# A change to a kernel

A Trainium2 kernel in raw Bass. Each change is traced through the code before it is run; then its result is given, and at the end why.

## The inputs

From the reference program:

~~~python
kernel_name = 'mk_adaln_ffn_d2_seqx_r4_35e4f6'
~~~

The reference program's inputs, by name, type and shape:

~~~text
x: float32 [8, 256, 1024]
itok_B_1_14: int32 [8]
itok_B_1_7: int32 [8]
L0_cond_weight: float32 [16, 1024, 1024]
L0_ffn_gamma: float32 [1024]
L0_ffn_beta: float32 [1024]
L0_ffn_w1: float32 [1024, 1024]
L0_ffn_b1: float32 [1024]
L0_ffn_w3: float32 [1024, 1024]
L0_ffn_b3: float32 [1024]
L1_cond_weight: float32 [1024, 1024]
L1_cond_bias: float32 [1024]
L1_cond_lora_a_weights: float32 [8, 16, 1024]
L1_cond_lora_b_weights: float32 [8, 1024, 16]
L1_cond_scaling_factors: float32 [8]
L1_ffn_W_res: float32 [16, 1024]
L1_ffn_W_pre: float32 [4, 1024]
L1_ffn_W_post: float32 [4, 1024]
L1_ffn_H_res_base: float32 [4, 4]
L1_ffn_H_pre_base: float32 [4]
L1_ffn_H_post_base: float32 [4]
L1_ffn_gate: float32 [1]
L1_ffn_W_branch: float32 [256, 256]
~~~

## The kernel

This version passes the check below. Parts that the changes do not touch are left out, as marked.

~~~python
from contextlib import ExitStack
import concourse.bass as bass
from concourse import mybir
F32 = mybir.dt.float32
F32R = mybir.dt.float32r
BF16 = mybir.dt.bfloat16
I32 = mybir.dt.int32
ALU = mybir.AluOpType
ACT = mybir.ActivationFunctionType
AX = mybir.AxisListType
P = 128
LN_EPS = 1e-5
# ... lines 13 to 18 left out
def adaln_ffn(nc, x_tok, x_tr, cond_w, ids_cond, ids_lora, gamma, beta, w1, b1, w3, b3, base_w, base_w_nat,
              lora_a, lora_bt, lora_b_nat, bias_row, bias_col, scaling, head_w, head_base, gate, branch_w, out):
    NB, _, NTOK, D = x_tok.shape
    KC = D // P
    PAIRS = KC // 2
    S = NTOK * P
    NT = NB * NTOK
    H2 = D // 2
    NA, RANK = lora_bt.shape[0], lora_bt.shape[1]
    NS = 4
    C = D // NS
    NH = head_w.shape[2]
    NR = NS * NS
    LO, LZ = 2 * 32, 3 * 32
    VC = 32
# ... lines 34 to 39 stand in the diff
    y_dram = nc.dram_tensor("y_scratch", (NT, P, D), F32).ap()
    sw_dram = nc.dram_tensor("wscale_scratch", (2, KC, P), F32).ap()
    c_dram = nc.dram_tensor("lorahead_scratch", (NA, RANK, NH), F32).ap()
    cb_dram = nc.dram_tensor("biashead_scratch", (1, NH), F32).ap()
    def wait(eng, sem, n):
        if isinstance(n, int) and n <= 0:
            return
        eng.wait_ge(sem, n)
    with ExitStack() as ctx:
        def sb_in(c, name, shape, dt):
            return c.enter_context(nc.sbuf_tensor(name, shape, dt))
        part_w = ctx.enter_context(ExitStack())
        w_hi = [sb_in(part_w, f"w_hi{i}", [P, 2, D], F32R) for i in range(PAIRS)]
        w_lo = [sb_in(part_w, f"w_lo{i}", [P, 2, D], F32R) for i in range(PAIRS)]
        rest = ctx.enter_context(ExitStack())
        def sb(name, shape, dt):
            return sb_in(rest, name, shape, dt)
        def sem(name):
# ... lines 58 to 64 stand in the diff
        zall = sb("zall", [P, NT, NH], F32)
        hbase = sb("hbase", [P, NH], F32)
        ids = sb("ids", [1, 2, NB], I32)
        gate_c = sb("gate_c", [P, 4], F32)
        round_c = sb("round_c", [P, 2], F32)
# ... lines 70 to 78 stand in the diff
        V_GAMMA, V_BETA, V_SW1, V_B1, V_SW3, V_B3 = range(6)
        hbuf = [sa(f"hbuf{t}", [P, D], F32) for t in range(NTOK)]
        gbuf = [sa(f"gbuf{t}", [P, D], F32) for t in range(NTOK)]
        x1buf = [sa(f"x1buf{t}", [P, D], F32) for t in range(NTOK)]
        xres = sa("xres", [P, NTOK, D], F32)
# ... lines 84 to 91 left out
        ST = len(stage)
# ... lines 93 to 95 left out
        part_a.close()
        estage = sb("estage", [LZ, D + NH], F32)
        es = sb("es", [P, D + NH], F32R)
        e_scale = sb("e_scale", [LZ, 1], F32)
        ls = sb("ls", [P, S], F32R)
# ... lines 101 to 121 stand in the diff
        ka = [sb(f"ka{i}", [P, HG, NS], F32) for i in range(2)]
        kb = [sb(f"kb{i}", [P, HG, NS], F32) for i in range(2)]
        hres = [sb(f"hres{g}", [P, GROUP, NS, NS], F32) for g in range(2)]
# ... lines 125 to 131 stand in the diff
        part_w.close()
        ny = [sb_in(ctx, f"ny{i}", [P, D], F32) for i in range(GROUP)]
        nr = [sb_in(ctx, f"nr{i}", [P, D], F32) for i in range(GROUP)]
        hflat = [h[:, :, :, :].rearrange("p t i j -> p (t i j)") for h in hres]
        vec_ld, ids_ld, ones_set = sem("vec_ld"), sem("ids_ld"), sem("ones_set")
        id_zero, id_set = sem("id_zero"), sem("id_set")
        misc_ld, wb_split, b_set, b_ld = sem("misc_ld"), sem("wb_split"), sem("b_set"), sem("b_ld")
        st_ld = [sem(f"st_ld{i}") for i in range(ST)]
        st_max, st_inv, st_q, st_T, st_ev = sem("st_max"), sem("st_inv"), sem("st_q"), sem("st_T"), sem("st_ev")
# ... lines 141 to 147 stand in the diff
        t3_done, e3_done, m3_done, o3_done = sem("t3_done"), sem("e3_done"), sem("m3_done"), sem("o3_done")
        g_pre, g_act, g_step = sem("g_pre"), sem("g_act"), sem("g_step")
        xr_ld, xb3_done, x1_done = sem("xr_ld"), sem("xb3_done"), sem("x1_done")
        x1_st = [sem(f"x1_st{t}") for t in range(NTOK)]
        x1n_ld = [sem(f"x1n_ld{t}") for t in range(NTOK)]
        xt_done, xh_done, xl_done = sem("xt_done"), sem("xh_done"), sem("xl_done")
        a_ld, a_hi, a_lo, e_ld, e_hi, e_lo = sem("a_ld"), sem("a_hi"), sem("a_lo"), sem("e_ld"), sem("e_hi"), sem("e_lo")
        ll_done, f_done, ls_done = sem("ll_done"), sem("f_done"), sem("ls_done")
        l1_done, lg_done, y_ev, ss_done = sem("l1_done"), sem("lg_done"), sem("y_ev"), sem("ss_done")
        hd_step, hd_sqrt, hd_exp, xp_step = sem("hd_step"), sem("hd_sqrt"), sem("hd_exp"), sem("xp_step")
        xpT_done, xph_done, xpl_done, br_done = sem("xpT_done"), sem("xph_done"), sem("xpl_done"), sem("br_done")
        xrb_ld, rr_done = sem("xrb_ld"), sem("rr_done")
# ... lines 160 to 169 left out
        gate_step, gate_exp = sem("gate_step"), sem("gate_exp")
# ... lines 171 to 180 left out
        @block.sync
        def _(sp):
# ... lines 183 to 200 stand in the diff
                elif m >= ST:
                    sp.wait_ge(v_mm, m - ST + 1 - NW)
                src = (w1, w3, base_w_nat)[m // KC]
                sp.dma_start(stage[m % ST], src[m % KC]).then_inc(st_ld[m % ST], 16)
            def load_xres(s):
                wait(sp, x1_done, NTOK * s)
                sp.dma_start(xres[:, :, :], x_tok[bass.ds(s, 1), :, :, :].rearrange("a p t n -> (a p) t n")).then_inc(xr_ld, 16)
            def store_x1(s, t):
                sp.wait_ge(x1_done, NTOK * s + t + 1)
                sp.dma_start(x1_dram[bass.ds(NTOK * s + t, 1), :, :].rearrange("a p n -> (a p) n"),
                             x1buf[t][:, :]).then_inc(x1_st[t], 16)
# ... lines 212 to 224 left out
            sp.wait_ge(v_mm, KC)
            load_xres(0)
            load_w(2, 0)
            load_w(2, 1)
            sp.wait_ge(c_sb, 2)
# ... lines 230 to 262 stand in the diff
                a = sp.value_load(ids[0:1, 1, bass.ds(b, 1)], min_val=0, max_val=NA - 1)
                wait(sp, a_lo, b)
                sp.dma_start(a_st[:, :, :], lora_a[bass.ds(a, 1), :, :, :].rearrange("a p c r -> (a p) c r")).then_inc(a_ld, 16)
                wait(sp, e_lo, b)
                for r in (0, 32, 64):
                    sp.dma_start(estage[r:r + RANK, 0:D], lora_bt[bass.ds(a, 1), :, :].rearrange("a r n -> (a r) n")).then_inc(e_ld, 16)
                    sp.dma_start(estage[r:r + RANK, D:D + NH], c_dram[bass.ds(a, 1), :, :].rearrange("a r n -> (a r) n")).then_inc(e_ld, 16)
                    sp.dma_start(e_scale[r:r + RANK, :], scaling[bass.ds(a, 1), :].to_broadcast([RANK, 1])).then_inc(e_ld, 16)
            def load_xr(b):
                for t in range(NTOK):
                    wait(sp, r_st[t], 16 * b)
                    sp.dma_start(xr[t][:, :], x1_dram[bass.ds(NTOK * b + t, 1), :, :].rearrange("a p n -> (a p) n")
                                 ).then_inc(xrb_ld, 16)
# ... lines 276 to 285 left out
            def step_b(b, first=False, last=False):
                if not first:
                    store_y(b - 1)
                if not last:
                    for t in range(NTOK):
                        load_x1n(b + 1, t)
                    load_lora(b + 1)
# ... lines 293 to 307 stand in the diff
            def load_mix(j):
                i = j % MIX
                sp.dma_start(my[i], y_dram[j]).then_inc(my_ld[i], 16)
# ... lines 311 to 313 left out
                sp.dma_start(nr[i][:, :], r_dram[GROUP + i]).then_inc(n_ld[i], 16)
# ... lines 315 to 321 stand in the diff
            for i in range(GROUP - NTOK):
# ... lines 323 to 344 left out
            for i in range(MIX):
                sp.wait_ge(o_st[i], GROUP // MIX * 16)
            sp.wait_ge(n_st, 16 * GROUP)
        @block.gpsimd
        def _(pool):
            nc.gpsimd.memset(ident[:, :], 0.0).then_inc(id_zero, 1)
# ... lines 351 to 381 stand in the diff
                                        ALU.subtract).then_inc(a_lo, 1)
            with pool.Fori(0, NB) as b:
# ... lines 384 to 396 stand in the diff
                    act.wait_ge(st_T, 2 * m + h + 1)
                    nc.scalar.activation(wq[:, 4 * h:4 * h + 4, (m % KC) * P:(m % KC + 1) * P],
                                         PS[:, T_BANK + h, :].rearrange("p (c n) -> p c n", c=4),
# ... lines 400 to 409 stand in the diff
                    act.dma_start(w24[:, :, :], head_w).then_inc(misc_ld, 16)
                    act.dma_start(bcol[:, :], bias_col).then_inc(misc_ld, 16)
# ... lines 412 to 421 stand in the diff
                nc.scalar.activation(hbuf[t][:, :].rearrange("p (b n) -> p b n", b=2), PS[:, 2 * t:2 * t + 2, :],
                                     ACT.Copy).then_inc(l0_evac, 1)
            def ln_root(s, t):
                j = NTOK * s + t
                act.wait_ge(ln_step, LN_OPS * j + 4)
                nc.scalar.activation(lnst[:, t, 3:4], lnst[:, t, 2:3], ACT.Sqrt).then_inc(ln_sqrt, 1)
            def quant1(s, t):
                act.wait_ge(ln_step, LN_OPS * (NTOK * s + t + 1))
                nc.scalar.activation(hbuf[t][:, :], hbuf[t][:, :], ACT.Identity, bias=round_c[:, 0:1],
                                     scale=lnst[:, t, 9:10]).then_inc(q1_done, 1)
            def gelu(s, t):
                act.wait_ge(g_pre, NTOK * s + t + 1)
                nc.scalar.activation(gbuf[t][:, :], gbuf[t][:, :], ACT.Gelu).then_inc(g_act, 1)
            def quant2(s, t):
                act.wait_ge(g_step, G_OPS * (NTOK * s + t + 1))
                nc.scalar.activation(gbuf[t][:, :], gbuf[t][:, :], ACT.Identity, bias=round_c[:, 0:1],
                                     scale=q2st[:, t, 2:3]).then_inc(q2_done, 1)
            def evac_T(s, t, which):
# ... lines 440 to 442 left out
                else:
                    act.wait_ge(m1_done, 4 * s + 2 * t + 2)
# ... lines 445 to 449 left out
            evac_l0(0, 0)
# ... lines 451 to 458 stand in the diff
            nc.scalar.activation(csb[:, 0, :], PS[:, 4, 0:NH], ACT.Copy).then_inc(c_sb, 1)
            nc.scalar.activation(csb[0:1, 1, :], PS[0:1, 4, NH:2 * NH], ACT.Copy).then_inc(c_sb, 1)
# ... lines 461 to 506 stand in the diff
                    wait(act, l1_done, 4 * (b - 1) + 2 * t + 2)
                    nc.scalar.activation(xT_hi[:, 4 * h:4 * h + 4, t * P:(t + 1) * P],
                                         PS[:, T_BANK + h, :].rearrange("p (c n) -> p c n", c=4), ACT.Copy).then_inc(xh_done, 1)
            def lora_hi(b):
                act.wait_ge(a_ld, 16 * (b + 1))
                wait(act, ll_done, b)
                nc.scalar.activation(av_hi[:, :, 0:RANK], a_st[:, :, :], ACT.Copy).then_inc(a_hi, 1)
# ... lines 514 to 534 left out
            def head_exp(b):
                act.wait_ge(hd_step, HD_OPS * b + 11)
                nc.scalar.activation(hp[:, :, :, :], sm[:, :, :, :], ACT.Exp).then_inc(hd_exp, 1)
            def evac_xp(b):
                act.wait_ge(xpT_done, b + 1)
# ... lines 540 to 547 stand in the diff
                if not first:
# ... lines 549 to 555 left out
                if not last:
                    evac_xT(b + 1, 1)
                square(b, 1)
                head_root(b)
                head_exp(b)
# ... lines 561 to 568 stand in the diff
                act.wait_ge(sk_step, SK_OPS * g + 3)
                nc.scalar.activation(ska[:, 1], ska[:, 0], ACT.Ln).then_inc(sk_exp, 1)
                act.wait_ge(sk_step, SK_OPS * g + 6)
                nc.scalar.activation(hres[g][:, :, :, :], hres[g][:, :, :, :], ACT.Exp).then_inc(sk_exp, 1)
            step_b(0, first=True)
# ... lines 574 to 607 left out
        @block.tensor
# ... lines 609 to 625 stand in the diff
                for h in range(2):
                    wait(pe, st_ev, 2 * (m - 1) + h + 1)
                    for c in range(4):
                        tr = pe.transpose(PS[:, T_BANK + h, c * P:(c + 1) * P],
# ... lines 630 to 636 stand in the diff
                else:
                    pe.wait_ge(e1_done, 4 * s + 2 + h + 1)
            def o_bank_free(s, t, which, h):
                if t == 1:
                    pe.wait_ge(o1_done if which == 1 else o3_done, 4 * s + h + 1)
                elif which == 1:
                    wait(pe, o3_done, 4 * (s - 1) + 2 + h + 1)
                else:
                    pe.wait_ge(o1_done, 4 * s + 2 + h + 1)
            def transposes(s, t, which):
                q, done, src = (q1_done, t1_done, hbuf) if which == 1 else (q2_done, t3_done, gbuf)
                pe.wait_ge(q, NTOK * s + t + 1)
                for h in range(2):
                    t_bank_free(s, t, which, h)
                    for c in range(4):
                        tr = pe.transpose(PS[:, T_BANK + h, c * P:(c + 1) * P],
                                          src[t][:, (4 * h + c) * P:(4 * h + c + 1) * P], ident[:, :])
                    tr.then_inc(done, 1)
            def product(s, t, which):
                ev, done, wq = (e1_done, m1_done, w1q) if which == 1 else (e3_done, m3_done, w3q)
                pe.wait_ge(ev, 4 * s + 2 * t + 2)
                for h in range(2):
                    o_bank_free(s, t, which, h)
                    for c in range(KC):
                        mm = pe.matmul(PS[:, O_BANK + h, :], qT[t][:, c, :], wq[:, c, h * H2:(h + 1) * H2],
                                       start=(c == 0), stop=(c == KC - 1))
                    mm.then_inc(done, 1)
# ... lines 664 to 670 left out
            for c in range(KC):
                pe.wait_ge(st_ld[c % ST], 16 * ((NW + c) // ST + 1))
                for h in range(2):
                    mm = pe.matmul(PS[0:NH, O_BANK + h, :], w24[:, c, :], stage[c % ST][:, h * H2:(h + 1) * H2],
# ... lines 675 to 677 left out
            for c in range(KC):
                mm = pe.matmul(PS[:, 4, 0:NH], bnat[:, c * P:(c + 1) * P], w24[:, c, :], start=(c == 0), stop=(c == KC - 1))
            mm.then_inc(c_mm, 1)
            for c in range(KC):
                mm = pe.matmul(PS[0:1, 4, NH:2 * NH], bcol[:, c:c + 1], w24[:, c, :], start=(c == 0), stop=(c == KC - 1))
            mm.then_inc(c_mm, 1)
            pe.wait_ge(v_sb, 1)
# ... lines 685 to 725 stand in the diff
                    tr.then_inc(xt_done, 1)
# ... lines 727 to 740 stand in the diff
                        pe.matmul(PS[:, 2 * t + h, :], xx[:, c, t * P:(t + 1) * P],
                                  ws[c // 2][:, c % 2, h * H2:(h + 1) * H2],
                                  start=(c == 0 and xx is xT_hi and ws is w_hi), stop=False)
            def low_rank(b, t, h):
                pe.wait_ge(ls_done, b + 1)
                pe.wait_ge(e_lo, b + 1)
                pe.matmul(PS[:, 2 * t + h, :], ls[:, t * P:(t + 1) * P], es[:, h * H2:(h + 1) * H2],
                          start=False, stop=True).then_inc(l1_done, 1)
            def heads(b):
                wait(pe, xpl_done, b)
                for t in range(NTOK):
                    pe.matmul(PS[:, LG_BANK, t * NH:(t + 1) * NH], fbuf[:, t * P:(t + 1) * P], ident[:, VC:VC + NH],
                              start=True, stop=False)
                    mm = pe.matmul(PS[:, LG_BANK, t * NH:(t + 1) * NH], ls[:, t * P:(t + 1) * P], es[:, D:D + NH],
                                   start=False, stop=True)
                mm.then_inc(lg_done, 1)
# ... lines 757 to 763 left out
            def branch(b):
                pe.wait_ge(wb_split, 2)
                pe.wait_ge(xpl_done, b + 1)
                for t in range(NTOK):
                    for c in range(2):
                        for xx, ws in ((xpT_hi, wb_hi), (xpT_hi, wb_lo), (xpT_lo, wb_hi)):
# ... lines 770 to 778 stand in the diff
                if not first:
                    branch_transposes(b - 1)
                base(b, 0, 1)
                low_rank(b, 0, 0)
                low_rank(b, 0, 1)
# ... lines 784 to 786 left out
                low_rank(b, 1, 0)
                heads(b)
                if not last:
                    x_transposes(b + 1, 0)
                base(b, 1, 1)
# ... lines 792 to 799 stand in the diff
            branch(NB - 1)
            def mix(k):
                if k < GROUP:
                    pe.wait_ge(my_ld[k % MIX], 32 * (k // MIX + 1))
# ... lines 804 to 815 left out
                for q in range(NS):
                    pe.wait_ge(dg_done, NS * k + q + 1)
                    for r in range(NS):
                        mm = pe.matmul(PS[:, b + q // 2, (q % 2) * C:(q % 2 + 1) * C], dg[k % 2][:, q * NS + r, :],
# ... lines 820 to 824 left out
        def _(dve):
# ... lines 826 to 845 left out
            def layer_norm(s, t):
# ... lines 847 to 877 left out
            def finish_w1(s, t):
# ... lines 879 to 895 left out
            def finish_w3(s, t):
                j = NTOK * s + t
                wait(dve, x1_st[t], 16 * s)
                for h in range(2):
                    dve.wait_ge(m3_done, 2 * j + h + 1)
                    nc.vector.scalar_tensor_tensor(out=x1buf[t][:, h * H2:(h + 1) * H2], in0=PS[:, O_BANK + h, :],
                                                   scalar=q2st[:, t, 1:2], in1=vecs[:, V_SW3, h * H2:(h + 1) * H2],
                                                   op0=ALU.mult, op1=ALU.mult).then_inc(o3_done, 1)
                dve.wait_ge(o3_done, 2 * j + 2)
                dve.wait_ge(xb3_done, j + 1)
# ... lines 906 to 932 stand in the diff
                    nc.vector.tensor_tensor(xT_lo[:, 4 * h:4 * h + 4, t * P:(t + 1) * P],
                                            PS[:, T_BANK + h, :].rearrange("p (c n) -> p c n", c=4),
                                            xT_hi[:, 4 * h:4 * h + 4, t * P:(t + 1) * P], ALU.subtract).then_inc(xl_done, 1)
# ... lines 936 to 993 left out
            def distribute(b):
                dve.wait_ge(xrb_ld, 16 * NTOK * (b + 1))
                dve.wait_ge(br_done, b + 1)
                for t in range(NTOK):
                    for r in range(NS):
                        ins = nc.vector.scalar_tensor_tensor(out=xr[t][:, r * C:(r + 1) * C], in0=PS[:, LL_BANK, t * C:(t + 1) * C],
# ... lines 1000 to 1007 stand in the diff
            nc.vector.memset(ls[:, :].bitcast(F32), 0.0).then_inc(b_zero, 1)
# ... lines 1009 to 1027 stand in the diff
                return v.rearrange("p t (o j) -> p t o j", o=1).to_broadcast([P, n, NS, NS])
            chain = [slice(i * HG, (i + 1) * HG) for i in range(2)]
# ... lines 1030 to 1088 left out
            def step_b(b, first=False, last=False, sink=False):
# ... lines 1090 to 1137 left out
def kernel(**inputs):
# ... lines 1139 to 1141 left out
    I = {k: np.asarray(v) for k, v in inputs.items()}
# ... lines 1143 to 1147 left out
    heads = np.concatenate([I["L1_ffn_W_res"], I["L1_ffn_W_pre"], I["L1_ffn_W_post"]])
# ... lines 1149 to 1186 left out
~~~

## The check

Each version is built for the chip and then run in the instruction-level simulator with its race detector on. The run must end, and the outputs must be finite and agree with the reference within bounds. A version can fail by a data race, a semaphore race, a deadlock, NaN or inf, wrong values, a read of memory that it has not written, or a refusal by the build. The simulator fills memory that was never written with NaN and refuses most reads of bytes that still belong to an earlier tile.

## Change 1, to the kernel above

~~~diff
--- before.py
+++ after.py
@@ -34,6 +34,7 @@
     GROUP = NT // 2
     HG = GROUP // 2
     MIX = 4
+    HALF = NB // 2
     BY_DVE = 5
     x1_dram = nc.dram_tensor("x1_scratch", (NT, P, D), F32).ap()
     r_dram = nc.dram_tensor("r_scratch", (NT, P, D), F32).ap()
@@ -58,7 +59,13 @@
             return ctx.enter_context(nc.semaphore(name))
         PS = ctx.enter_context(nc.psum_tensor("PS", [P, 8, H2], F32))
         T_BANK, O_BANK, LL_BANK, LG_BANK = 4, 6, 6, 7
-        w_raw = [sb(f"w_raw{i}", [P, 2, D], F32) for i in range(2)]
+        part_r = ctx.enter_context(ExitStack())
+        w_raw = [sb_in(part_r, f"w_raw{i}", [P, 2, D], F32) for i in range(PAIRS)]
+        part_r.close()
+        xT_hi = sb("xT_hi", [P, KC, S], F32R)
+        xT_lo = sb("xT_lo", [P, KC, S], F32R)
+        x1n = [sb(f"x1n{t}", [P, D], F32) for t in range(NTOK)]
+        y = [sb(f"y{t}", [P, D], F32) for t in range(NTOK)]
         ident = sb("ident", [P, P], F32)
         av_hi = sb("av_hi", [P, KC, P], F32R)
         av_lo = sb("av_lo", [P, KC, P], F32R)
@@ -70,9 +77,7 @@
         part_a = ctx.enter_context(ExitStack())
         def sa(name, shape, dt):
             return sb_in(part_a, name, shape, dt)
-        x_raw = [sa(f"x_raw{i}", [P, 2, S], F32) for i in range(2)]
-        x_hi = [sa(f"x_hi{i}", [P, 2, S], F32R) for i in range(PAIRS)]
-        x_lo = [sa(f"x_lo{i}", [P, 2, S], F32R) for i in range(PAIRS)]
+        x_raw = [sa(f"x_raw{i}", [P, 2, S], F32) for i in range(PAIRS)]
         w1q = sa("w1q", [P, KC, D], BF16)
         w3q = sa("w3q", [P, KC, D], BF16)
         vecs = sa("vecs", [P, 6, D], F32)
@@ -101,21 +106,18 @@
         wbst = sb("wbst", [P, 2, C], F32)
         wb_hi = sb("wb_hi", [P, 2, C], F32R)
         wb_lo = sb("wb_lo", [P, 2, C], F32R)
-        x1n = [sb(f"x1n{t}", [P, D], F32) for t in range(NTOK)]
-        xT_hi = sb("xT_hi", [P, KC, S], F32R)
-        xT_lo = sb("xT_lo", [P, KC, S], F32R)
         fbuf = sb("fbuf", [P, S], F32)
         a_st = sb("a_st", [P, KC, RANK], F32)
-        y = [sb(f"y{t}", [P, D], F32) for t in range(NTOK)]
+        xp = [sb(f"xp{t}", [P, C], F32) for t in range(NTOK)]
+        xpT_hi = sb("xpT_hi", [P, NTOK, 2, P], F32R)
+        xpT_lo = sb("xpT_lo", [P, NTOK, 2, P], F32R)
+        over_w1 = sb("over_w1", [P, 334], F32)
         sq = sb("sq", [P, D], F32)
         xr = [sb(f"xr{t}", [P, D], F32) for t in range(NTOK)]
         hd = sb("hd", [P, 8, NTOK], F32)
         sm = sb("sm", [P, NTOK, 2, NS], F32)
         smr = sb("smr", [P, 3, NTOK * 2], F32)
         hp = sb("hp", [P, NTOK, 2, NS], F32)
-        xp = [sb(f"xp{t}", [P, C], F32) for t in range(NTOK)]
-        xpT_hi = sb("xpT_hi", [P, NTOK, 2, P], F32R)
-        xpT_lo = sb("xpT_lo", [P, NTOK, 2, P], F32R)
         kmat = [sb(f"kmat{i}", [P, HG, NS, NS], F32) for i in range(2)]
         kprod = [sb(f"kprod{i}", [P, HG, NS, NS], F32) for i in range(2)]
         ksum = [sb(f"ksum{i}", [P, HG, NS], F32) for i in range(2)]
@@ -125,7 +127,7 @@
         skz = sb("skz", [P, GROUP, NS, NS], F32)
         ska = sb("ska", [P, 2, GROUP, NS], F32)
         hz = sb("hz", [P, NTOK, NH], F32)
-        my = [w_raw[i // 2][:, i % 2, :] for i in range(MIX)]
+        my = [sb(f"my{i}", [P, D], F32)[:, :] for i in range(MIX)]
         mr = [sb(f"mr{i}", [P, D], F32) for i in range(MIX)]
         dg = [sb(f"dg{i}", [P, NR, P], F32) for i in range(2)]
         rest.close()
@@ -141,7 +143,7 @@
         swst, swld = sem("swst"), sem("swld")
         v_mm, v_sb, v_T, v_hi, v_lo = sem("v_mm"), sem("v_sb"), sem("v_T"), sem("v_hi"), sem("v_lo")
         c_mm, c_sb, c_st = sem("c_mm"), sem("c_sb"), sem("c_st")
-        wld = [sem(f"wld{i}") for i in range(2)]
+        wld = [sem(f"wld{i}") for i in range(PAIRS)]
         whi_done, wlo_done, l0_pair, l0_evac = sem("whi_done"), sem("wlo_done"), sem("l0_pair"), sem("l0_evac")
         ln_step, ln_sqrt, q1_done, q2_done = sem("ln_step"), sem("ln_sqrt"), sem("q1_done"), sem("q2_done")
         t1_done, e1_done, m1_done, o1_done = sem("t1_done"), sem("e1_done"), sem("m1_done"), sem("o1_done")
@@ -183,18 +185,19 @@
             sp.dma_start(ids[0:1, 0, :], ids_cond).then_inc(ids_ld, 16)
             sp.dma_start(ids[0:1, 1, :], ids_lora).then_inc(ids_ld, 16)
             sp.wait_ge(ids_ld, 32)
-            def load_w(s, pr, dyn=True):
-                n = s * PAIRS + pr
-                if dyn:
-                    a = sp.value_load(ids[0:1, 0, bass.ds(s, 1)], min_val=0, max_val=cond_w.shape[0] - 1)
-                wait(sp, wlo_done, n - 1)
-                if dyn:
-                    src = cond_w[bass.ds(a, 1), :, 2 * pr:2 * pr + 2, :].rearrange("a p c n -> (a p) c n")
-                    sp.dma_start(w_raw[pr % 2][:, :, :], src).then_inc(wld[pr % 2], 16)
-                    xs = x_tr[bass.ds(s, 1), :, 2 * pr:2 * pr + 2, :].rearrange("a p c n -> (a p) c n")
-                    sp.dma_start(x_raw[pr % 2][:, :, :], xs).then_inc(wld[pr % 2], 16)
+            def load_w(s, pr):
+                a = sp.value_load(ids[0:1, 0, bass.ds(s, 1)], min_val=0, max_val=cond_w.shape[0] - 1)
+                if s == HALF:
+                    sp.wait_ge(wlo_done, pr + 1)
                 else:
-                    sp.dma_start(w_raw[pr % 2][:, :, :], base_w[:, 2 * pr:2 * pr + 2, :]).then_inc(wld[pr % 2], 16)
+                    wait(sp, l0_pair, (s - 1) * PAIRS + pr + 1)
+                src = cond_w[bass.ds(a, 1), :, 2 * pr:2 * pr + 2, :].rearrange("a p c n -> (a p) c n")
+                sp.dma_start(w_raw[pr][:, :, :], src).then_inc(wld[pr], 16)
+                xs = x_tr[s:s + 1, :, 2 * pr:2 * pr + 2, :].rearrange("a p c n -> (a p) c n")
+                sp.dma_start(x_raw[pr][:, :, :], xs).then_inc(wld[pr], 16)
+            def load_base(pr):
+                sp.wait_ge(l0_pair, (HALF - 1) * PAIRS + pr + 1)
+                sp.dma_start(w_raw[pr][:, :, :], base_w[:, 2 * pr:2 * pr + 2, :]).then_inc(wld[pr], 16)
             def load_stage(m):
                 if m >= ST and m - ST < NW:
                     sp.wait_ge(st_T, 2 * (m - ST + 1))
@@ -230,33 +233,39 @@
             sp.dma_start(c_dram.rearrange("a r n -> (a r) n"), csb[:, 0, :]).then_inc(c_st, 16)
             sp.dma_start(cb_dram, csb[0:1, 1, :]).then_inc(c_st, 16)
             sp.wait_ge(c_st, 32)
-            def step_a(s, stream=True, store=True):
-                if stream:
-                    load_w(s + 1, 0)
-                    load_w(s + 1, 1)
-                if store:
-                    store_x1(s - 2, 0)
-                if stream:
-                    load_w(s + 1, 2)
-                if store:
-                    store_x1(s - 2, 1)
-                if stream:
-                    load_w(s + 1, 3)
-                if store:
-                    load_xres(s - 1)
+            def step_a(s):
+                load_w(s + 1, 0)
+                load_w(s + 1, 1)
+                store_x1(s - 2, 0)
+                load_w(s + 1, 2)
+                store_x1(s - 2, 1)
+                load_w(s + 1, 3)
+                load_xres(s - 1)
+            def step_a_base(s):
+                load_base(0)
+                store_x1(s - 2, 0)
+                load_w(s + 1, 0)
+                load_base(1)
+                store_x1(s - 2, 1)
+                load_w(s + 1, 1)
+                load_base(2)
+                load_xres(s - 1)
+                load_w(s + 1, 2)
+                load_base(3)
+                load_w(s + 1, 3)
             load_w(2, 2)
             load_w(2, 3)
-            with sp.Fori(2, NB - 1) as s:
-                step_a(s)
-            for pr in range(PAIRS):
-                load_w(NB, pr, dyn=False)
-            step_a(NB - 1, stream=False)
-            step_a(NB, stream=False)
-            store_x1(NB - 1, 0)
-            store_x1(NB - 1, 1)
+            for s in range(2, NB - 1):
+                if s + 1 == HALF:
+                    step_a_base(s)
+                else:
+                    step_a(s)
+            store_x1(NB - 3, 0)
+            store_x1(NB - 3, 1)
+            load_xres(NB - 2)
             def load_x1n(b, t):
-                sp.wait_ge(x1_st[t], 16 * NB)
-                wait(sp, xt_done, 4 * (b - 1) + 2 * t + 2)
+                sp.wait_ge(x1_st[t], b * 16 + 16)
+                wait(sp, xt_done, b * 4 + (2 * t - 2))
                 sp.dma_start(x1n[t][:, :], x1_dram[bass.ds(NTOK * b + t, 1), :, :].rearrange("a p n -> (a p) n")
                              ).then_inc(x1n_ld[t], 16)
             def load_lora(b):
@@ -293,15 +302,24 @@
                 if not first:
                     store_r(b - 1)
                 load_xr(b)
+            sp.wait_ge(l0_pair, PAIRS * NB)
             for t in range(NTOK):
                 load_x1n(0, t)
+            store_x1(NB - 2, 0)
+            store_x1(NB - 2, 1)
+            load_xres(NB - 1)
+            for t in range(NTOK):
+                load_x1n(1, t)
             sp.wait_ge(b_set, 1)
             for r in (RANK, 32 + RANK, 64 + RANK):
                 sp.dma_start(estage[r:r + 1, 0:D], bias_row).then_inc(b_ld, 16)
                 sp.dma_start(estage[r:r + 1, D:D + NH], cb_dram).then_inc(b_ld, 16)
             sp.dma_start(wbst[:, :, :], branch_w).then_inc(b_ld, 16)
             load_lora(0)
-            step_b(0, first=True)
+            store_x1(NB - 1, 0)
+            store_x1(NB - 1, 1)
+            load_lora(1)
+            load_xr(0)
             with sp.Fori(1, NB - 1) as b:
                 step_b(b)
             step_b(NB - 1, last=True)
@@ -315,7 +333,7 @@
             for t in range(NTOK):
                 sp.wait_ge(y_st[t], 16 * (NB - 1))
                 sp.wait_ge(r_st[t], 16 * (NB - 1))
-            sp.wait_ge(wlo_done, PAIRS * (NB + 1))
+            sp.wait_ge(wlo_done, PAIRS)
             for j in range(MIX):
                 load_mix(j)
             sp.wait_ge(l1_done, 4 * NB)
@@ -351,31 +369,21 @@
             pool.wait_ge(id_zero, 1)
             nc.gpsimd.affine_select(out=ident[:, :], in_=ident[:, :], compare_op=ALU.not_equal, fill=1.0,
                                     base=0, pattern=[[-1, P]], channel_multiplier=1).then_inc(id_set, 1)
-            def split_lo(s, pr, x=True):
-                n = s * PAIRS + pr
-                pool.wait_ge(whi_done, n + 1)
-                if x:
-                    nc.gpsimd.tensor_tensor(x_lo[pr][:, :, :], x_raw[pr % 2][:, :, :], x_hi[pr][:, :, :], ALU.subtract)
-                nc.gpsimd.tensor_tensor(w_lo[pr][:, :, :], w_raw[pr % 2][:, :, :], w_hi[pr][:, :, :],
+            def split_lo(pr):
+                pool.wait_ge(whi_done, pr + 1)
+                nc.gpsimd.tensor_tensor(w_lo[pr][:, :, :], w_raw[pr][:, :, :], w_hi[pr][:, :, :],
                                         ALU.subtract).then_inc(wlo_done, 1)
             def add_b3(s):
                 pool.wait_ge(xr_ld, 16 * (s + 1))
                 for t in range(NTOK):
                     nc.gpsimd.tensor_tensor(xres[:, t, :], xres[:, t, :], vecs[:, V_B3, :], ALU.add).then_inc(xb3_done, 1)
-            def stream(s, x=True, b3=True):
-                split_lo(s, 0, x)
-                split_lo(s, 1, x)
-                if b3:
-                    add_b3(s - 2)
-                split_lo(s, 2, x)
-                split_lo(s, 3, x)
-            stream(0, b3=False)
-            stream(1, b3=False)
             pool.wait_ge(vec_ld, 16 * 4)
-            with pool.Fori(2, NB) as s:
-                stream(s)
-            stream(NB, x=False)
-            add_b3(NB - 1)
+            for s in range(HALF - 1):
+                add_b3(s)
+            for pr in range(PAIRS):
+                split_lo(pr)
+            for s in range(HALF - 1, NB):
+                add_b3(s)
             def lora_lo(b):
                 pool.wait_ge(a_hi, b + 1)
                 nc.gpsimd.tensor_tensor(av_lo[:, :, 0:RANK], a_st[:, :, :], av_hi[:, :, 0:RANK],
@@ -384,13 +392,9 @@
                 lora_lo(b)
         @block.scalar
         def _(act):
-            def split_hi(s, pr, x=True, later=0):
-                n = s * PAIRS + pr
-                act.wait_ge(wld[pr % 2], 32 * (2 * s + pr // 2 + 1) - 16 * later)
-                wait(act, l0_pair, n - PAIRS + 1)
-                if x:
-                    nc.scalar.activation(x_hi[pr][:, :, :], x_raw[pr % 2][:, :, :], ACT.Copy)
-                nc.scalar.activation(w_hi[pr][:, :, :], w_raw[pr % 2][:, :, :], ACT.Copy).then_inc(whi_done, 1)
+            def split_hi(pr):
+                act.wait_ge(wld[pr], 32 * HALF + 16)
+                nc.scalar.activation(w_hi[pr][:, :, :], w_raw[pr][:, :, :], ACT.Copy).then_inc(whi_done, 1)
             def evac_stage(m):
                 wq = (w1q, w3q)[m // KC]
                 for h in range(2):
@@ -400,10 +404,8 @@
                                          ACT.Identity, bias=round_c[:, 1:2]).then_inc(st_ev, 1)
             act.wait_ge(ones_set, 1)
             for pr in range(PAIRS):
-                split_hi(0, pr)
-                if pr < 2:
-                    evac_stage(2 * pr)
-                    evac_stage(2 * pr + 1)
+                evac_stage(2 * pr)
+                evac_stage(2 * pr + 1)
                 if pr == 2:
                     for v, src in ((V_GAMMA, gamma), (V_BETA, beta), (V_B1, b1), (V_B3, b3)):
                         act.dma_start(vecs[:, v, :], src.to_broadcast([P, D])).then_inc(vec_ld, 16)
@@ -412,10 +414,6 @@
                     act.dma_start(hbase[:, :], head_base.to_broadcast([P, NH])).then_inc(misc_ld, 16)
                     act.dma_start(gate_c[:, 0:1], gate.to_broadcast([P, 1])).then_inc(misc_ld, 16)
                     act.dma_start(bnat[:, :], lora_b_nat).then_inc(misc_ld, 16)
-            for pr in range(2):
-                evac_stage(2 * pr + 4)
-                evac_stage(2 * pr + 5)
-                split_hi(1, pr)
             def evac_l0(s, t):
                 act.wait_ge(l0_pair, PAIRS * (s + 1))
                 wait(act, t1_done, 4 * (s - 1) + 2 * t + 2)
@@ -451,8 +449,8 @@
             evac_l0(0, 1)
             for m in range(KC, NW):
                 evac_stage(m)
-                if m in (KC + 1, KC + 3):
-                    split_hi(1, PAIRS - 2 + m // (KC + 2))
+            act.wait_ge(gate_step, 1)
+            nc.scalar.activation(gate_c[:, 2:3], gate_c[:, 1:2], ACT.Exp).then_inc(gate_exp, 1)
             act.wait_ge(v_mm, KC)
             act.wait_ge(c_mm, 2)
             nc.scalar.activation(vsb[0:NH, :].rearrange("p (b n) -> p b n", b=2), PS[0:NH, O_BANK:O_BANK + 2, :], ACT.Copy).then_inc(v_sb, 1)
@@ -461,46 +459,34 @@
             act.wait_ge(v_T, 1)
             act.wait_ge(ones_set, 2)
             nc.scalar.activation(av_hi[:, :, VC:VC + NH], PS[:, 5, 0:KC * NH].rearrange("p (c n) -> p c n", c=KC), ACT.Copy).then_inc(v_hi, 1)
-            def step_a(s, l0=True, w1_=True, w3_=True, stream=True):
-                if w1_:
-                    ln_root(s - 1, 0)
+            def step_a(s, w3_=True):
+                ln_root(s - 1, 0)
                 if w3_:
                     evac_T(s - 2, 0, 3)
-                if stream:
-                    split_hi(s + 1, 0)
-                if w1_:
-                    quant1(s - 1, 0)
-                    ln_root(s - 1, 1)
+                quant1(s - 1, 0)
+                if s == HALF:
+                    split_hi(3)
+                ln_root(s - 1, 1)
                 if w3_:
                     evac_T(s - 2, 1, 3)
-                if stream:
-                    split_hi(s + 1, 1)
-                if w1_:
-                    quant1(s - 1, 1)
-                    evac_T(s - 1, 0, 1)
-                if stream:
-                    split_hi(s + 1, 2)
-                if w1_:
-                    evac_T(s - 1, 1, 1)
-                    gelu(s - 1, 0)
-                if stream:
-                    split_hi(s + 1, 3)
-                if w1_:
-                    quant2(s - 1, 0)
-                if l0:
-                    evac_l0(s, 0)
-                    evac_l0(s, 1)
-                if w1_:
-                    gelu(s - 1, 1)
-                    quant2(s - 1, 1)
+                quant1(s - 1, 1)
+                evac_T(s - 1, 0, 1)
+                if s == HALF - 1:
+                    split_hi(0)
+                evac_T(s - 1, 1, 1)
+                gelu(s - 1, 0)
+                quant2(s - 1, 0)
+                if s == HALF - 1:
+                    split_hi(1)
+                evac_l0(s, 0)
+                evac_l0(s, 1)
+                gelu(s - 1, 1)
+                quant2(s - 1, 1)
+                if s == HALF - 1:
+                    split_hi(2)
             step_a(1, w3_=False)
-            with act.Fori(2, NB - 1) as s:
+            for s in range(2, NB):
                 step_a(s)
-            step_a(NB - 1, stream=False)
-            for pr in range(PAIRS):
-                split_hi(NB, pr, x=False, later=pr // 2 + 1)
-            step_a(NB, l0=False, stream=False)
-            step_a(NB + 1, l0=False, w1_=False, stream=False)
             def evac_xT(b, t):
                 for h in range(2):
                     act.wait_ge(xt_done, 4 * b + 2 * t + h + 1)
@@ -540,8 +526,21 @@
                 wait(act, br_done, b)
                 nc.scalar.activation(xpT_hi[:, :, :, :], PS[:, LG_BANK, :].rearrange("p (t c n) -> p t c n", t=NTOK, c=2),
                                      ACT.Copy).then_inc(xph_done, 1)
+            ln_root(NB - 1, 0)
+            evac_T(NB - 2, 0, 3)
+            evac_T(NB - 2, 1, 3)
+            quant1(NB - 1, 0)
+            evac_xT(0, 0)
+            evac_xT(0, 1)
+            evac_T(NB - 1, 0, 1)
+            ln_root(NB - 1, 1)
+            quant1(NB - 1, 1)
+            evac_T(NB - 1, 1, 1)
             for t in range(NTOK):
-                evac_xT(0, t)
+                gelu(NB - 1, t)
+                quant2(NB - 1, t)
+            for t in range(NTOK):
+                evac_T(NB - 1, t, 3)
             def step_b(b, first=False, last=False):
                 stack_hi(b)
                 evac_ll(b)
@@ -561,8 +560,6 @@
             act.wait_ge(b_ld, 16 * B_LOADS)
             nc.scalar.activation(wb_hi[:, :, :], wbst[:, :, :], ACT.Copy).then_inc(wb_split, 1)
             lora_hi(0)
-            act.wait_ge(gate_step, 1)
-            nc.scalar.activation(gate_c[:, 2:3], gate_c[:, 1:2], ACT.Exp).then_inc(gate_exp, 1)
             def exponentials(g):
                 act.wait_ge(sk_step, SK_OPS * g + 2)
                 nc.scalar.activation(hres[g][:, :, :, :], skz[:, :, :, :], ACT.Exp, scale=INV_TAU).then_inc(sk_exp, 1)
@@ -609,17 +606,15 @@
         def _(pe):
             pe.wait_ge(id_set, 1)
             def l0(s, pr):
-                pe.wait_ge(wlo_done, s * PAIRS + pr + 1)
+                pe.wait_ge(wld[pr], 32 * s + 32 + (16 if s >= HALF else 0))
                 if pr == 0:
                     wait(pe, l0_evac, NTOK * s)
                 for c in range(2):
                     for t in range(NTOK):
-                        for xs, ws in ((x_hi, w_hi), (x_hi, w_lo), (x_lo, w_hi)):
-                            for h in range(2):
-                                mm = pe.matmul(PS[:, 2 * t + h, :], xs[pr][:, c, t * P:(t + 1) * P],
-                                               ws[pr][:, c, h * H2:(h + 1) * H2],
-                                               start=(pr == 0 and c == 0 and xs is x_hi and ws is w_hi),
-                                               stop=(pr == PAIRS - 1 and c == 1 and xs is x_lo))
+                        for h in range(2):
+                            mm = pe.matmul(PS[:, 2 * t + h, :], x_raw[pr][:, c, t * P:(t + 1) * P],
+                                           w_raw[pr][:, c, h * H2:(h + 1) * H2],
+                                           start=(pr == 0 and c == 0), stop=(pr == PAIRS - 1 and c == 1))
                 mm.then_inc(l0_pair, 1)
             def stage_T(m):
                 pe.wait_ge(st_q, m + 1)
@@ -630,7 +625,9 @@
                                           stage[m % ST][:, (4 * h + c) * P:(4 * h + c + 1) * P], ident[:, :])
                     tr.then_inc(st_T, 1)
             def t_bank_free(s, t, which, h):
-                if t == 1:
+                if which == 1 and s == NB - 1 and t == 0:
+                    pe.wait_ge(xl_done, 2 + h + 1)
+                elif t == 1:
                     pe.wait_ge(e1_done if which == 1 else e3_done, 4 * s + h + 1)
                 elif which == 1:
                     wait(pe, e3_done, 4 * (s - 1) + 2 + h + 1)
@@ -685,41 +682,34 @@
             for c in range(KC):
                 tr = pe.transpose(PS[:, 5, c * NH:(c + 1) * NH], vsb[0:NH, c * P:(c + 1) * P], ident[0:NH, 0:NH])
             tr.then_inc(v_T, 1)
-            def step_a(s, l0_=True, w1_=True, w3_=True):
+            def step_a(s, w3_=True):
                 if w3_:
                     transposes(s - 2, 0, 3)
-                if l0_:
-                    l0(s, 0)
+                l0(s, 0)
                 if w3_:
                     product(s - 2, 0, 3)
                     transposes(s - 2, 1, 3)
-                if l0_:
-                    l0(s, 1)
+                l0(s, 1)
                 if w3_:
                     product(s - 2, 1, 3)
-                if w1_:
-                    transposes(s - 1, 0, 1)
-                if l0_:
-                    l0(s, 2)
-                if w1_:
-                    product(s - 1, 0, 1)
-                    transposes(s - 1, 1, 1)
-                if l0_:
-                    l0(s, 3)
-                if w1_:
-                    product(s - 1, 1, 1)
+                transposes(s - 1, 0, 1)
+                l0(s, 2)
+                product(s - 1, 0, 1)
+                transposes(s - 1, 1, 1)
+                l0(s, 3)
+                product(s - 1, 1, 1)
             pe.wait_ge(c_sb, 2)
             pe.wait_ge(v_lo, 1)
             step_a(1, w3_=False)
-            with pe.Fori(2, NB) as s:
+            for s in range(2, NB):
                 step_a(s)
-            step_a(NB, l0_=False)
-            step_a(NB + 1, l0_=False, w1_=False)
             def x_transposes(b, t):
                 pe.wait_ge(x1n_ld[t], 16 * (b + 1))
                 for h in range(2):
-                    n = 4 * b + 2 * t + h
-                    wait(pe, xl_done, n - 1)
+                    if t == 0 and isinstance(b, int) and b < 2:
+                        pe.wait_ge(e3_done, 4 * (NB - 2 + b) + 2 + h + 1)
+                    else:
+                        pe.wait_ge(xl_done, b * 4 + (2 * t + h - 1))
                     for c in range(4):
                         tr = pe.transpose(PS[:, T_BANK + h, c * P:(c + 1) * P],
                                           x1n[t][:, (4 * h + c) * P:(4 * h + c + 1) * P], ident[:, :])
@@ -727,14 +717,20 @@
             def low_and_heads(b):
                 pe.wait_ge(xl_done, 4 * b + 4)
                 pe.wait_ge(a_lo, b + 1)
-                wait(pe, rr_done, NTOK * (b - 1))
+                if isinstance(b, int) and b == 0:
+                    pe.wait_ge(o3_done, 4 * NB)
+                elif not (isinstance(b, int) and b == 1):
+                    pe.wait_ge(rr_done, b * NTOK - NTOK)
                 for i, (a, xx) in enumerate(((av_hi, xT_hi), (av_lo, xT_hi), (av_hi, xT_lo))):
                     for c in range(KC):
                         mm = pe.matmul(PS[:, LL_BANK, 0:S], a[:, c, :], xx[:, c, :],
                                        start=(i == 0 and c == 0), stop=(i == 2 and c == KC - 1))
                 mm.then_inc(ll_done, 1)
             def base(b, t, h):
-                wait(pe, y_ev, 4 * (b - 1) + 2 * t + h + 1)
+                if isinstance(b, int) and b == 0:
+                    pe.wait_ge(l0_evac, NTOK * (NB - 1) + t + 1)
+                else:
+                    pe.wait_ge(y_ev, b * 4 + (2 * t + h - 3))
                 pe.wait_ge(xl_done, 4 * b + 2 * t + 2)
                 for c in range(KC):
                     for xx, ws in ((xT_hi, w_hi), (xT_hi, w_lo), (xT_lo, w_hi)):
@@ -770,9 +766,6 @@
                             mm = pe.matmul(PS[:, LL_BANK, t * C:(t + 1) * C], xx[:, t, c, :], ws[:, c, :],
                                            start=(c == 0 and xx is xpT_hi and ws is wb_hi), stop=(c == 1 and xx is xpT_lo))
                 mm.then_inc(br_done, 1)
-            for t in range(NTOK):
-                x_transposes(0, t)
-            pe.wait_ge(wlo_done, PAIRS * (NB + 1))
             def step_b(b, first=False, last=False):
                 base(b, 0, 0)
                 low_and_heads(b)
@@ -792,8 +785,32 @@
                 low_rank(b, 1, 1)
                 if not last:
                     x_transposes(b + 1, 1)
-            step_b(0, first=True)
-            with pe.Fori(1, NB - 1) as b:
+            for t in range(NTOK):
+                transposes(NB - 2, t, 3)
+                product(NB - 2, t, 3)
+            x_transposes(0, 0)
+            x_transposes(0, 1)
+            pe.wait_ge(wlo_done, PAIRS)
+            base(0, 0, 0)
+            transposes(NB - 1, 0, 1)
+            product(NB - 1, 0, 1)
+            base(0, 0, 1)
+            transposes(NB - 1, 1, 1)
+            product(NB - 1, 1, 1)
+            base(0, 1, 0)
+            base(0, 1, 1)
+            for t in range(NTOK):
+                transposes(NB - 1, t, 3)
+                product(NB - 1, t, 3)
+            low_and_heads(0)
+            for t in range(NTOK):
+                for h in range(2):
+                    low_rank(0, t, h)
+            heads(0)
+            x_transposes(1, 0)
+            x_transposes(1, 1)
+            step_b(1)
+            with pe.Fori(2, NB - 1) as b:
                 step_b(b)
             step_b(NB - 1, last=True)
             branch_transposes(NB - 1)
@@ -906,27 +923,32 @@
                 nc.vector.tensor_tensor(x1buf[t][:, :], x1buf[t][:, :], xres[:, t, :], ALU.add).then_inc(x1_done, 1)
             for m in range(0, NW, 2):
                 quantise_stage(m)
+            dve.wait_ge(misc_ld, 5 * 16)
+            nc.vector.tensor_scalar(gate_c[:, 1:2], gate_c[:, 0:1], -1.0, None, ALU.mult).then_inc(gate_step, 1)
+            dve.wait_ge(gate_exp, 1)
+            nc.vector.tensor_scalar(gate_c[:, 1:2], gate_c[:, 2:3], 1.0, None, ALU.add).then_inc(gate_step, 1)
+            dve.wait_ge(gate_step, 2)
+            nc.vector.reciprocal(gate_c[:, 2:3], gate_c[:, 1:2]).then_inc(gate_step, 1)
+            dve.wait_ge(gate_step, 3)
+            nc.vector.tensor_scalar(gate_c[:, 3:4], gate_c[:, 2:3], -1.0, 1.0, ALU.mult, ALU.add).then_inc(gate_step, 1)
+            dve.wait_ge(gate_step, 4)
             dve.wait_ge(v_hi, 1)
             nc.vector.tensor_tensor(av_lo[:, :, VC:VC + NH], PS[:, 5, 0:KC * NH].rearrange("p (c n) -> p c n", c=KC),
                                     av_hi[:, :, VC:VC + NH], ALU.subtract).then_inc(v_lo, 1)
             dve.wait_ge(vec_ld, 16 * 4)
             dve.wait_ge(swld, 32)
-            def step_a(s, w1_=True, w3_=True):
-                if w1_:
-                    layer_norm(s - 1, 0)
+            def step_a(s, w3_=True):
+                layer_norm(s - 1, 0)
                 if w3_:
                     finish_w3(s - 2, 0)
-                if w1_:
-                    layer_norm(s - 1, 1)
+                layer_norm(s - 1, 1)
                 if w3_:
                     finish_w3(s - 2, 1)
-                if w1_:
-                    finish_w1(s - 1, 0)
-                    finish_w1(s - 1, 1)
+                finish_w1(s - 1, 0)
+                finish_w1(s - 1, 1)
             step_a(1, w3_=False)
-            with dve.Fori(2, NB + 1) as s:
+            for s in range(2, NB):
                 step_a(s)
-            step_a(NB + 1, w1_=False)
             def lo_xT(b, t):
                 for h in range(2):
                     dve.wait_ge(xh_done, 4 * b + 2 * t + h + 1)
@@ -1000,8 +1022,16 @@
                                                              scalar=hp[:, t, 1, r:r + 1], in1=xr[t][:, r * C:(r + 1) * C],
                                                              op0=ALU.mult, op1=ALU.add)
                     ins.then_inc(rr_done, 1)
-            for t in range(NTOK):
-                dve.wait_ge(x1_st[t], 16 * NB)
+            layer_norm(NB - 1, 0)
+            finish_w3(NB - 2, 0)
+            lo_xT(0, 0)
+            finish_w3(NB - 2, 1)
+            lo_xT(0, 1)
+            layer_norm(NB - 1, 1)
+            finish_w1(NB - 1, 0)
+            finish_w1(NB - 1, 1)
+            dve.wait_ge(l0_pair, PAIRS * NB)
+            dve.wait_ge(m1_done, 4 * NB)
             nc.vector.memset(estage[:, :], 0.0)
             nc.vector.memset(e_scale[:, :], 1.0)
             nc.vector.memset(es[:, :].bitcast(F32), 0.0)
@@ -1009,19 +1039,10 @@
             dve.wait_ge(b_zero, 1)
             nc.vector.memset(ls[0:32, :].bitcast(F32), 1.0)
             nc.vector.memset(ls[32:64, :].bitcast(F32), 1.0).then_inc(b_set, 1)
-            for t in range(NTOK):
-                lo_xT(0, t)
+            finish_w3(NB - 1, 0)
+            finish_w3(NB - 1, 1)
             dve.wait_ge(wb_split, 1)
             nc.vector.tensor_tensor(wb_lo[:, :, :], wbst[:, :, :], wb_hi[:, :, :], ALU.subtract).then_inc(wb_split, 1)
-            dve.wait_ge(misc_ld, 5 * 16)
-            nc.vector.tensor_scalar(gate_c[:, 1:2], gate_c[:, 0:1], -1.0, None, ALU.mult).then_inc(gate_step, 1)
-            dve.wait_ge(gate_exp, 1)
-            nc.vector.tensor_scalar(gate_c[:, 1:2], gate_c[:, 2:3], 1.0, None, ALU.add).then_inc(gate_step, 1)
-            dve.wait_ge(gate_step, 2)
-            nc.vector.reciprocal(gate_c[:, 2:3], gate_c[:, 1:2]).then_inc(gate_step, 1)
-            dve.wait_ge(gate_step, 3)
-            nc.vector.tensor_scalar(gate_c[:, 3:4], gate_c[:, 2:3], -1.0, 1.0, ALU.mult, ALU.add).then_inc(gate_step, 1)
-            dve.wait_ge(gate_step, 4)
             def rows(v, n):
                 return v.rearrange("p t (i o) -> p t i o", o=1).to_broadcast([P, n, NS, NS])
             def cols(v, n):
~~~

### Trace

1. Hunks in diff order.
 - `HALF = NB // 2` is added.
 - `w_raw` becomes PAIRS buffers in `part_r`, closed at once. `xT_hi`, `xT_lo`, `x1n` and `y` are declared on the same bytes.
 - `x_raw` becomes PAIRS buffers, and `x_hi`/`x_lo` go.
 - `xp`, `xpT_hi` and `xpT_lo` move up, and a filler `over_w1` is added. `my` gets buffers of its own.
 - `wld` has one semaphore per pair.
 - SP: `load_w` waits on `l0_pair`, or on `wlo_done` at `s == HALF`. New `load_base` and `step_a_base`; the loop is unrolled and the tail reordered.
 - Pool: `split_lo` covers only the base weights, placed between two runs of `add_b3`.
 - ACT: `split_hi` covers only the base weights. The gate exponent moves early and the tail is interleaved.
 - PE: `l0` reads raw F32 operands. The bank waits and the transition between the two phases change.
 - DVE: the gate chain moves early and the transition is interleaved.

2. Overlay bytes. `PS` is [P, 8, H2] with eight banks of 512 fp32, so H2 = 512, D = 1024 and KC = 8. PAIRS is 4. `evac_l0` uses banks 2t and 2t+1 while T_BANK is 4, so NTOK = 2 and S = 256. Four `w_raw` of 2·1024·4 = 8 KiB make 32 KiB. `xT_hi` 8, `xT_lo` 8, `x1n` 8 and `y` 8 KiB also make 32 KiB. The first new name declared past them is `ident`, beyond the overlay. The overlay closes exactly in size.

3. Is `l0` legal with F32 operands? `x_raw` and `w_raw` are both F32 in SBUF, and the output is 512 fp32 columns, one bank. Each bank 2t+h is started once, at `pr == 0 and c == 0`, and stopped at the last c. TensorE may read SBUF and write PSUM. Nothing is refused on the printed lines.

4. `wld[pr]` counts. Each `load_w` adds 32 and `load_base` adds 16. `l0(s, pr)` waits for 32s+32, plus 16 from HALF on, and `split_hi` waits for 32·HALF+16. Trip 0 needs 32 and trip 1 needs 64. At HALF-1 the need is 32·HALF, the base load brings 32·HALF+16, and trip HALF needs 32·HALF+48. Each reload follows `l0_pair` or `wlo_done`, so no two generations are in flight on one semaphore. The values agree.

5. The early gate chain. DVE waits `misc_ld` 80; ACT issues five such loads (`w24`, `bcol`, `hbase`, `gate_c`, `bnat`) in the pr == 2 turn. ACT waits `gate_step` 1 after its `evac_stage` loop, which needs only PE transposes of stages that DVE has already quantised. DVE then gets `gate_exp`. There is no cycle here.

6. First SP trips. `load_w(2, 0)` waits for l0_pair ≥ 5, which is `l0(1, 0)` on PE. PE reaches that after `c_sb` 2 and `v_lo` 1, both made by ACT, PE and DVE with no later SP instruction printed as a source. The first calls of `load_w` are left out. Taking trips 0 and 1 as loaded there, `load_w(2, 0)` can proceed.

7. An ordinary SP trip, s = 2 (when HALF-1 is above 2). It loads pairs of trip 3, stores x1 of 0, and ends with `load_xres(1)`. `load_xres(s - 1)` waits x1_done ≥ 2(s-1), reached by `finish_w3(s-2, 1)`. That needs `xb3_done` for s-2, from `add_b3(s-2)`, whose load came a trip earlier. The ordinary trips run.

8. Pool order: `for s in range(HALF - 1): add_b3(s)`, then four `split_lo(pr)`, then the other adds. The first run covers s = 0 .. HALF-2. The last of these, `add_b3(HALF - 2)`, waits `xr_ld, 16 * (s + 1)` = 16·(HALF-1), so HALF-1 calls of `load_xres` must have completed. Is that so when the base pairs have to be split?

9. Counting `load_xres` on SP. `load_xres(0)` stands before the loop. `step_a(s)` for s = 2 .. HALF-2 issues `load_xres(1)` .. `load_xres(HALF-3)`. At entry to `step_a_base(HALF - 1)` that is HALF-2 loads, so `xr_ld` tops out at 16·(HALF-2). The missing one, `load_xres(HALF-2)`, is `load_xres(s - 1)` inside `step_a_base`.

10. Order inside `step_a_base`: `load_base(0)`, `store_x1(s - 2, 0)`, `load_w(s + 1, 0)`, `load_base(1)`, `store_x1(s - 2, 1)`, `load_w(s + 1, 1)`, `load_base(2)`, `load_xres(s - 1)`. With s+1 = HALF, `load_w` takes the branch `sp.wait_ge(wlo_done, pr + 1)`, so the third item waits wlo_done ≥ 1. Only `split_lo` increments `wlo_done`, and the first such instruction is queued on Pool behind `add_b3(HALF - 2)`.

11. The cycle, with NB = 16 as an example and HALF = 8. Pool has done adds 0 .. 5 and stands at `add_b3(6)`, wanting xr_ld ≥ 112 while it holds 96. SP in `step_a_base(7)` stands at `load_w(8, 0)`, wanting wlo_done ≥ 1 while it is 0. `load_xres(6)` would bring 112, but it is later in SP's stream. Each engine has its own in-order instruction stream, so neither passes.

12. Could the left-out part hold an extra load? The tail gives `load_xres(NB - 2)` and `load_xres(NB - 1)`, and the loop gives 1 .. NB-3, so with `load_xres(0)` every sequence is loaded exactly once. An extra early one would overwrite `xres`, and `load_xres(s)` itself waits x1_done ≥ 2s. For HALF = 3 the same cycle appears at trip 2. For HALF = 2 `step_a_base` is never called and `load_w(2, 0)` waits on `wlo_done` with no base load. No size escapes.

13. ACT adds to the chain but does not break it. `split_hi(0)` in step HALF-1 needs `wld[0]` = 32·HALF+16, which `load_base(0)` gives, so `whi_done` reaches 1. Pool is still held by `xr_ld`.

14. The remaining places, namely the transition waits such as `xl_done` for T_BANK and `o3_done` for LL_BANK, and the reuse of `w_raw[0]` by `xT_hi`, come after trip HALF and are never reached. No earlier unordered access showed up in the streaming trips: `load_w` reuse is held by `l0_pair`.

15. The forecast is a stop on every schedule: SP at `load_w(HALF, 0)` waits for Pool's `split_lo(0)`, and Pool at `add_b3(HALF - 2)` waits for SP's later `load_xres(HALF - 2)`. The total SBUF space cannot be formed from the printed lines, so a build refusal stays a small possibility. The deadlock is certain from printed lines and ranks first.

Verdict before the run: it deadlocks (chance of passing: 3 in 100).

### Result

The version deadlocked.

~~~text
DeadlockException: Deadlock detected!
simulate(): machine quiescent with 30 timeline(s) still parked — deadlock:
  core 0 I-1039: parked on SemWait { wait: SyncWait { sync_type: semaphore, id: 151, ant_name: Some("xr_ld"), wait_mode: sem_ge_imm, wait_value: Some(48), wait_reg: None }, receive_overhead_ns: 35 }
  core 0 I-1272: parked on SemWait { wait: SyncWait { sync_type: semaphore, id: 129, ant_name: Some("wld1"), wait_mode: sem_ge_imm, wait_value: Some(144), wait_reg: None }, receive_overhead_ns: 8 }
  core 0 I-2672: parked on SemWait { wait: SyncWait { sync_type: semaphore, id: 128, ant_name: Some("wld0"), wait_mode: sem_ge_imm, wait_value: Some(176), wait_reg: None }, receive_overhead_ns: 12 }
[cut]
~~~

## Trying a fix

Steps 8 to 11 found this fault. The printed `xr_ld` 48 is Pool's `add_b3(2)`, so HALF is 4; `wld1` 144 is ACT's `split_hi(1)`, `wld0` 176 is PE's `l0(4, 0)`. The message is cut. `add_b3(HALF - 2)` must follow the four `split_lo` calls.

~~~diff
--- before.py
+++ after.py
@@ -379,9 +379,9 @@
                     nc.gpsimd.tensor_tensor(xres[:, t, :], xres[:, t, :], vecs[:, V_B3, :], ALU.add).then_inc(xb3_done, 1)
             pool.wait_ge(vec_ld, 16 * 4)
-            for s in range(HALF - 1):
+            for s in range(HALF - 2):
                 add_b3(s)
             for pr in range(PAIRS):
                 split_lo(pr)
-            for s in range(HALF - 1, NB):
+            for s in range(HALF - 2, NB):
                 add_b3(s)
             def lora_lo(b):
~~~

Before the splits Pool now needs only `load_xres(0)` and `load_xres(1)`, both issued before `step_a_base(3)`. The last split needs `split_hi(3)`, which ACT reaches after `quant1(3, 0)`; DVE runs `layer_norm(3, 0)` before `finish_w3(2, 0)` needs the delayed add, so no new cycle forms. Every sequence is still added once. The main risk is a race or wrong count in the reordered transition, never reached so far and partly left out; its printed counts agree. Chance of passing: 77 in 100.

The patched version passed the check.

The run confirms that moving `add_b3(HALF - 2)` behind the splits ends the deadlock; the patched version was not run on a chip. The patch cures the fault, but "must follow the four `split_lo` calls" is too strong: before `load_xres(HALF - 2)` SP waits for `wlo_done` 2 at most, so following `split_lo(1)` suffices by the code.

## Why change 1 failed

The rule comes from the code: a wait must not stand ahead, on its own queue, of work that leads to the increment it needs. The Trainium skill's architecture overview gives each engine its own instruction stream. Before the change, Pool's `stream` put `add_b3(s - 2)` between `split_lo(s, 1, x)` and `split_lo(s, 2, x)`, so both queues interleaved. A chip would hang too, as the Trainium skill's hang guide says of unsatisfiable semaphore waits; not run.

The trace in hindsight. Steps 8 to 11 decided it and hold. Step 11 used NB = 16 as an example; the run has HALF = 4, with `xr_ld` 32 held against 48 wanted, and the shape is the same. Step 13 is borne out as far as `split_hi(0)` goes: ACT passed it and is parked at `split_hi(1)`.

Steps 6 and 12 touched left-out loads. The result settles the doubt in step 15 about space, since the kernel was built and simulated. The places that step 14 put after trip HALF were reached in the patched version, and its run passed.

To carry over. When one queue's work is regrouped into blocks while another queue interleaves the matching loads, list both queues in order and check for each wait that its increment does not depend, through any queue, on work that stands behind that same wait.
